# A change to a kernel

A Trainium2 kernel in Tile for eight cores. Each change is traced through the code before it is run; then its result is given, and at the end why.

## The inputs

From the reference program:

~~~python
kernel_name = 'mk_sandwich_d1_jaxref_r4_703b8e'
~~~

The reference program's inputs, by name, type and shape, before any split over the cores:

~~~text
L0_attn_u: bfloat16 [8, 2048, 256]
L0_attn_A_log: bfloat16 [64]
L0_attn_D: bfloat16 [256]
L0_attn_C_re: bfloat16 [256, 64]
L0_attn_C_im: bfloat16 [256, 64]
L0_attn_log_dt: bfloat16 [256]
L0_ffn_Wg: bfloat16 [8, 256]
L0_ffn_bg: bfloat16 [8]
L0_ffn_w1: bfloat16 [8, 512, 256]
L0_ffn_w2: bfloat16 [8, 256, 256]
~~~

## The kernel

This version passes the check below.

~~~python
import numpy as np
import concourse.bass as bass
import concourse.tile as tile
from concourse import mybir
from concourse.libnrt import PhysicalAddress, get_dma_mask_from_physical, logical_to_physical_core_id
F32 = mybir.dt.float32
F16 = mybir.dt.float16
BF16 = mybir.dt.bfloat16
ALU = mybir.AluOpType
ACTF = mybir.ActivationFunctionType
AX = mybir.AxisListType
PSUM = bass.MemoryType.PSUM
DRAM = bass.MemoryType.DRAM
GROUPS = [list(range(8))]
P = 128
NCH = 16
MC = 32
NS = 64
EPS = 1e-5
def to_root(arm):
    rank = arm.logical % 8
    phys = logical_to_physical_core_id(arm.logical - rank, arm.node_id_4, trn_type="TRN2")
    pa = PhysicalAddress.from_phys(phys)
    return rank, pa.pnc, pa.rid, get_dma_mask_from_physical(arm.pa.phys, phys)
def input_shard_spec():
    ax = ("core_a", "core_b", "hbm")
    return {
        "L0_attn_u": (ax, None, None),
        "L0_attn_D": (ax,),
        "L0_attn_C_re": (ax, None),
        "L0_attn_log_dt": (ax,),
        "L0_ffn_w1": (ax, None, None),
        "L0_ffn_w2": (ax, None, None),
    }
def kernel(tc, ins, outs):
    nc = tc.nc
    out = outs[0]
    u = ins["L0_attn_u"]
    V, S, G, T = nc.vector, nc.scalar, nc.gpsimd, nc.tensor
    from contextlib import ExitStack
    with ExitStack() as es:
        cp = es.enter_context(tc.tile_pool(name="const", bufs=1))
        big = es.enter_context(tc.tile_pool(name="big", bufs=1))
        sm = es.enter_context(tc.tile_pool(name="small", bufs=3))
        wk = es.enter_context(tc.tile_pool(name="work", bufs=3))
        cvs = ExitStack()
        cv = cvs.enter_context(tc.tile_pool(name="conv", bufs=1))
        CW = 128 + 255 + 129 + 1 + 128 + 256
        cst = np.zeros((P, CW), np.float16)
        cst[:, 0:128] = np.eye(P)
        cst[np.arange(P), 128 + 127 - np.arange(P)] = 1.0
        cst[:, 383:512] = np.arange(129)[None, :]
        cst[:, 512] = -(127.0 - np.arange(P))
        cst[0, 513] = 1.0
        cst[0, 641 : 641 + 64] = 1.0
        cst[0, 641 + 128 + 64 : 641 + 256] = 1.0
        cst_t = nc.inline_tensor(cst, name="c_all")
        c16 = cp.tile([P, CW], F16, name="c16")
        xt = big.tile([P, NCH, 256], BF16, name="xt")
        prow = cp.tile([1, 128], BF16, name="prow")
        cd = cp.tile([MC, 2, NS], BF16, name="cd")
        S.dma_start(out=prow[:, 0:64], in_=ins["L0_attn_A_log"][:].rearrange("(o m) -> o m", o=1))
        S.dma_start(out=prow[:, 64:96], in_=ins["L0_attn_log_dt"][:].rearrange("(o m) -> o m", o=1))
        nc.sync.dma_start(out=xt[:, 0:4, :], in_=u[0, 0:512, :].rearrange("(c p) d -> p c d", p=P))
        G.dma_start(out=c16[:], in_=cst_t[:, :])
        S.dma_start(
            out=cd[:], in_=ins["L0_attn_C_re"][:, :].unsqueeze(1).to_broadcast([MC, 2, NS])
        )
        S.dma_start(out=prow[:, 96:128], in_=ins["L0_attn_D"][:].rearrange("(o m) -> o m", o=1))
        for g in range(1, 4):
            nc.sync.dma_start(
                out=xt[:, 4 * g : 4 * g + 4, :],
                in_=u[0, 512 * g : 512 * (g + 1), :].rearrange("(c p) d -> p c d", p=P),
            )
        w1n = cp.tile([P, 4, 256], BF16, name="w1n")
        nc.sync.dma_start(out=w1n[:], in_=ins["L0_ffn_w1"][0].rearrange("(b p) d -> p b d", p=P))
        w2n = cp.tile([P, 2, 256], BF16, name="w2n")
        nc.sync.dma_start(out=w2n[:], in_=ins["L0_ffn_w2"][0].rearrange("(b p) k -> p b k", p=P))
        wgn = cp.tile([8, 256], BF16, name="wgn")
        nc.sync.dma_start(out=wgn[:], in_=ins["L0_ffn_Wg"][:, :])
        bgb = cp.tile([P, 8], BF16, name="bgb")
        nc.sync.dma_start(out=bgb[:], in_=ins["L0_ffn_bg"][:].partition_broadcast(P))
        S.preload_act_table_set("natural_log_exp_and_others")
        idh = c16[:, 0:128]
        jbig = c16[:, 128:383]
        iota = c16[:, 383:512]
        row0 = c16[0:1, 513:641]
        half = [c16[0:1, 641:769], c16[0:1, 769:897]]
        eps_t = cp.tile([P, 1], F32, name="eps_t")
        V.memset(eps_t[:], EPS)
        ones = cp.tile([1, P], BF16, name="ones")
        V.memset(ones[:], 1.0)
        E1 = cv.tile([P, 16, 2, P], F16, name="E1")
        Gz = cv.tile([P, 16, 2, P], F16, name="Gz")
        AQ = cv.tile([P, 16, 8, 16], F32, name="AQ")
        aq = cv.tile([P, 16], F32, name="aq")
        um = cv.tile([P, 8, 17, MC], F16, name="um")
        T0 = cv.tile([P, MC, P], F16, name="T0")
        cnz = cv.tile([P, 16, 2], F16, name="cnz")
        V.memset(um[:, :, 0, :], 0.0)
        V.memset(E1[:, :, 0, 64:128], 0.0)
        V.memset(E1[:, :, 1, 0:64], 0.0)
        V.memset(Gz[64:128, :, 0, :], 0.0)
        V.memset(Gz[0:64, :, 1, :], 0.0)
        V.memset(AQ[:, :, :, 0:1], 0.0)
        V.memset(cnz[:], 0.0)
        def ln_consts(stats, n, want_nmr=True):
            sme = sm.tile([P, n], F32, name="sme")
            V.tensor_tensor(sme[:], stats[:, :, 1], stats[:, :, 4], op=ALU.add)
            dme = sm.tile([P, n], F32, name="dme")
            V.tensor_tensor(dme[:], stats[:, :, 1], stats[:, :, 4], op=ALU.subtract)
            vs = sm.tile([P, n], F32, name="vs")
            V.tensor_tensor(vs[:], stats[:, :, 2], stats[:, :, 5], op=ALU.add)
            d2 = sm.tile([P, n], F32, name="d2")
            V.scalar_tensor_tensor(d2[:], dme[:], 0.25, dme[:], op0=ALU.mult, op1=ALU.mult)
            var = sm.tile([P, n], F32, name="var")
            V.scalar_tensor_tensor(var[:], vs[:], 1.0 / 256, d2[:], op0=ALU.mult, op1=ALU.add)
            return sme, var
        def rstd_act(var, n):
            lv = sm.tile([P, n], F32, name="lv")
            S.activation(lv[:], var[:], ACTF.Ln, bias=eps_t[:])
            rs = sm.tile([P, n], F32, name="rs")
            S.activation(rs[:], lv[:], ACTF.Exp, scale=-0.5)
            return rs
        MAGIC = float(0x5F3759DF)
        def rstd_dve(var, n):
            v = sm.tile([P, n], F32, name="nv")
            V.tensor_scalar(v[:], var[:], EPS, None, op0=ALU.add)
            y = sm.tile([P, n], F32, name="ny")
            V.tensor_scalar(
                y[:].bitcast(mybir.dt.int32), v[:].bitcast(mybir.dt.int32), -0.5, MAGIC, op0=ALU.mult, op1=ALU.add
            )
            for _ in range(3):
                a = sm.tile([P, n], F32, name="na")
                V.scalar_tensor_tensor(a[:], y[:], -0.5, y[:], op0=ALU.mult, op1=ALU.mult)
                b = sm.tile([P, n], F32, name="nb")
                V.tensor_tensor(b[:], a[:], v[:], op=ALU.mult)
                y2 = sm.tile([P, n], F32, name="ny")
                V.scalar_tensor_tensor(y2[:], b[:], 1.5, y[:], op0=ALU.add, op1=ALU.mult)
                y = y2
            return y
        def neg_mean_rstd(sme, rs, n):
            nm = sm.tile([P, n], F32, name="nm%d" % n)
            V.scalar_tensor_tensor(nm[:], sme[:], -0.5, rs[:], op0=ALU.mult, op1=ALU.mult)
            return nm
        ENG = mybir.EngineType
        ms = tc.manual_schedule(engines={ENG.PE, ENG.Activation, ENG.DVE})
        ms.__enter__()
        kp = cvs.enter_context(tc.tile_pool(name="kprep", bufs=1))
        kps_ = ExitStack()
        kpp = kps_.enter_context(tc.tile_pool(name="kps", bufs=1, space=PSUM))
        tpp = kps_.enter_context(tc.tile_pool(name="tpp", bufs=3, space=PSUM))
        pp = kpp.tile([P, 160], F32, name="pp")
        T.matmul(pp[:, 0:96], ones[:], prow[:, 0:96], start=True, stop=True)
        T.matmul(pp[0:64, 96:97], prow[:, 0:64], ones[:, 0:1], start=True, stop=True)
        T.matmul(pp[64:128, 96:97], prow[:, 0:64], ones[:, 0:1], start=True, stop=True)
        for h in range(2):
            T.matmul(
                pp[:, 97:113], half[h], prow[:, 64:96].rearrange("p (q h) -> p h q", h=2)[:, h, :],
                start=(h == 0), stop=(h == 1),
            )
        ep = kp.tile([P, 113], F32, name="ep")
        S.activation(ep[:], pp[:, 0:113], ACTF.Exp)
        lamb, dtb, lamc, dtp = ep[:, 0:64], ep[:, 64:96], ep[:, 96:97], ep[:, 97:113]
        neg = kp.tile([P, 1], F32, name="neg")
        G.tensor_copy(neg[:], c16[:, 512:513])
        idb = cp.tile([P, P], BF16, name="idb")
        G.tensor_copy(idb[:], idh)
        cwp = kpp.tile([P, MC + 16], BF16, name="cwp")
        ctp = cwp[:, 0:MC]
        T.transpose(ctp, cd[:].rearrange("m h n -> m (h n)"), idb[0:MC, 0:MC])
        nld = kp.tile([P, 16], F32, name="nld")
        Z = kp.tile([P, 16, 129], F32, name="Z")
        W = kp.tile([P, 16, 2, NS], F32, name="W")
        xs = cv.tile([P, 8, NCH, MC], F16, name="xs")
        wall = big.tile([P, 8, 1536], BF16, name="wall")
        wsrc = big.tile([P, 1536], BF16, name="wsrc")
        wps = kpp.tile([P, 12, P], BF16, name="wps")
        EX = kp.tile([P, 16, 129], F16, name="EX")
        kth = kp.tile([P, MC], F16, name="kth")
        wgT = cp.tile([P, 2, 8], F16, name="wgT")
        wgp = cwp[:, MC:].rearrange("p (h e) -> p h e", h=2)
        rs_, nm_, sv = {}, {}, {}
        def ln1_stats(g):
            st = sm.tile([P, 4, 6], F32, name="st1")
            for k in range(4):
                V.bn_stats(st[:, k, :], xt[:, 4 * g + k, :])
            sv[g] = ln_consts(st, 4)
        def ln1_rstd(g):
            rs_[g] = rstd_act(sv[g][1], 4)
        def ln1_nm(g):
            nm_[g] = neg_mean_rstd(sv[g][0], rs_[g], 4)
        def ln1_norm(g, k, eng):
            c = 4 * g + k
            dst = xs[:, :, c, :]
            src = xt[:, c, :].rearrange("p (s m) -> p s m", s=8)
            if eng == 0:
                V.tensor_scalar(dst, src, rs_[g][:, k : k + 1], nm_[g][:, k : k + 1], op0=ALU.mult, op1=ALU.add)
            else:
                S.activation(dst, src, ACTF.Identity, scale=rs_[g][:, k : k + 1], bias=nm_[g][:, k : k + 1])
        ln1_stats(0)
        ln1_rstd(0)
        V.tensor_scalar(nld[:], dtp, lamc, -1.0, op0=ALU.mult, op1=ALU.mult)
        G.tensor_tensor(
            Z[:],
            nld[:].unsqueeze(2).to_broadcast([P, 16, 129]),
            iota.unsqueeze(1).to_broadcast([P, 16, 129]),
            op=ALU.mult,
        )
        S.activation(aq[:], nld[:], ACTF.Exp, scale=128.0)
        ctv = ctp.rearrange("p (q h) -> p q h", h=2)
        V.tensor_copy(cnz[0:64, :, 0], ctv[0:64, :, 0])
        V.tensor_copy(cnz[64:128, :, 1], ctv[64:128, :, 1])
        ln1_stats(1)
        ln1_rstd(1)
        ln1_nm(0)
        ln1_norm(0, 0, 0)
        ln1_norm(0, 1, 0)
        ln1_norm(0, 2, 1)
        ln1_norm(0, 3, 1)
        G.tensor_tensor(
            W[:].rearrange("p q h n -> p (q h) n"),
            dtb.unsqueeze(2).to_broadcast([P, MC, NS]),
            lamb.unsqueeze(1).to_broadcast([P, MC, NS]),
            op=ALU.mult,
        )
        for h in range(2):
            for b in range(4):
                T.transpose(wps[:, 4 * h + b, :], w1n[:, b, 128 * h : 128 * h + 128], idb[:])
        for kb in range(2):
            for b in range(2):
                T.transpose(wps[:, 8 + 2 * kb + b, :], w2n[:, b, 128 * kb : 128 * kb + 128], idb[:])
        for h in range(2):
            T.transpose(wgp[:, h, :], wgn[:, 128 * h : 128 * h + 128], idb[0:8, 0:8])
        ln1_stats(2)
        ln1_rstd(2)
        ln1_nm(1)
        ln1_norm(1, 0, 0)
        ln1_norm(1, 1, 0)
        ln1_norm(1, 2, 1)
        ln1_norm(1, 3, 1)
        S.activation(EX[:, 0:8, :], Z[:, 0:8, :], ACTF.Exp)
        ln1_stats(3)
        ln1_rstd(3)
        ln1_nm(2)
        ln1_norm(2, 0, 0)
        ln1_norm(2, 1, 0)
        ln1_norm(2, 2, 0)
        ln1_norm(2, 3, 1)
        S.activation(EX[:, 8:16, :], Z[:, 8:16, :], ACTF.Exp)
        ln1_nm(3)
        ln1_norm(3, 0, 0)
        ln1_norm(3, 1, 0)
        ln1_norm(3, 2, 0)
        ln1_norm(3, 3, 1)
        kps = pp[:, 128:160]
        T.matmul(kps, row0, prow[:, 96:128], start=True, stop=False)
        for q in range(16):
            T.matmul(kps[:, 2 * q : 2 * q + 2], EX[:, q, 0:128], cnz[:, q, :], start=False, stop=(q == 15))
        V.tensor_copy(kth[:], kps)
        V.tensor_copy(wgT[:], wgp)
        S.activation(wsrc[:], wps[:].rearrange("p a b -> p (a b)"), ACTF.Copy)
        S.activation(E1[:, :, 0, 0:64], W[:, :, 0, :], ACTF.Exp, scale=neg[:])
        S.activation(E1[:, :, 1, 64:128], W[:, :, 1, :], ACTF.Exp, scale=neg[:])
        with tc.collective(replica_groups=GROUPS, shared_outs=[um[:], wall[:]], sems=2) as cx:
            i1 = cx.remote_dma_broadcast_einops(
                um[:, :, 1:17, :], xs[:], remote_sem=cx.sems[0], rearrange="R p S c m -> S p R c m"
            )
            i2 = cx.remote_dma_broadcast_einops(
                wall[:], wsrc[:], remote_sem=cx.sems[1], repeat="R p f -> S p R f"
            )
            cx.wait_inc(cx.sems[0], i1, acquire=[um[:]])
            cx.wait_inc(cx.sems[1], i2, acquire=[wall[:]])
        for q in range(16):
            G.tensor_copy(AQ[:, q, :, 1:16], aq[:, q : q + 1].unsqueeze(2).to_broadcast([P, 8, 15]))
        G.tensor_tensor(
            Gz[64:128, :, 1, :], EX[64:128, :, 1:129], cnz[64:128, :, 1:2].to_broadcast([64, 16, P]), op=ALU.mult
        )
        for ib in range(8):
            tps0 = tpp.tile([P, 16, MC], F32, name="tps0")
            for ii in range(16):
                i = 16 * ib + ii
                T.matmul(tps0[:, ii, :], jbig[:, 127 - i : 255 - i], kth[:], start=True, stop=True)
            dst = T0[:, :, 16 * ib : 16 * ib + 16].rearrange("p m i -> p i m")
            if ib % 2 == 0:
                V.tensor_copy(dst, tps0[:])
            else:
                S.activation(dst, tps0[:], ACTF.Copy)
            if ib == 4:
                V.tensor_tensor(
                    Gz[0:64, :, 0, :], EX[0:64, :, 1:129], cnz[0:64, :, 0:1].to_broadcast([64, 16, P]), op=ALU.mult
                )
        kps_.close()
        lands = {}
        for c0, n in [(12, 2), (14, 1), (15, 1)]:
            lands[c0] = big.tile([P, 8 * n * 256], BF16, name="land%d" % c0)
            G.memset(lands[c0][:].bitcast(F32), 0.0)
        ys = cv.tile([P, 2, 8, 8, MC], F16, name="ys")
        yr = big.tile([P, 2, 8, 8, MC], F16, name="yr")
        with tc.tile_pool(name="vps", bufs=2, space=PSUM) as vpp, tc.tile_pool(name="yps", bufs=5, space=PSUM) as ypp:
            vt, yt, xt_ = {}, {}, {}
            def conv_v(g):
                vt[g] = vpp.tile([P, 4, P], F32, name="vp")
                for k in range(4):
                    q = 4 * g + k
                    for h in range(2):
                        T.matmul(
                            vt[g][:, k, :], E1[:, q, h, :], um[:, :, 0:16, 2 * q + h], start=(h == 0), stop=(h == 1)
                        )
            def conv_scan(g):
                sx = xt_[g] = wk.tile([P, 4, P], F16, name="sx")
                V.tensor_tensor_scan(
                    sx[:].rearrange("p k t -> p (k t)"),
                    AQ[:, 4 * g : 4 * g + 4].rearrange("p k b c -> p (k b c)"),
                    vt[g][:].rearrange("p k t -> p (k t)"),
                    0.0,
                    op0=ALU.mult,
                    op1=ALU.add,
                )
            def conv_y(g):
                for j in range(2):
                    yp = ypp.tile([P, 4, P], F32, name="yp")
                    for kk in range(4):
                        q, h = 4 * g + 2 * j + kk // 2, kk % 2
                        T.matmul(yp[:, kk, :], T0[:, 2 * q + h, :], um[:, :, 1:17, 2 * q + h], start=True, stop=False)
                        T.matmul(yp[:, kk, :], Gz[:, q, h, :], xt_[g][:, q - 4 * g, :], start=False, stop=True)
                    m0 = 8 * g + 4 * j
                    for cf in range(2):
                        dst = ys[:, cf, :, :, m0 : m0 + 4].rearrange("p b c m -> p m b c")
                        ysrc = yp[:].rearrange("p m (b f c) -> p m b f c", b=8, f=2)[:, :, :, cf, :]
                        if j == 0 or g < 2 or cf == 0:
                            S.activation(dst, ysrc, ACTF.Copy)
                        else:
                            V.tensor_copy(dst, ysrc)
            conv_v(0)
            conv_scan(0)
            conv_v(1)
            conv_scan(1)
            conv_y(0)
            conv_v(2)
            conv_scan(2)
            conv_y(1)
            conv_v(3)
            conv_scan(3)
            conv_y(2)
            conv_y(3)
            with tc.collective(replica_groups=GROUPS, shared_outs=[yr[:]], sems=2) as cx:
                inc = [
                    cx.remote_dma_broadcast_einops(
                        yr[:, pc], ys[:, pc], remote_sem=cx.sems[pc], rearrange="R p S c m -> S p R c m"
                    )
                    for pc in range(2)
                ]
                for pc in range(2):
                    cx.wait_inc(cx.sems[pc], inc[pc], acquire=[yr[:, pc]])
        cvs.close()
        late = es.enter_context(tc.tile_pool(name="late", bufs=1))
        t1 = late.tile([P, NCH, 256], F32, name="t1")
        xT = late.tile([P, 2, 2048], F16, name="xT")
        mine = late.tile([P, NCH, 256], BF16, name="mine")
        cres = cp.tile([P, NCH], F32, name="cres")
        ce = cp.tile([P, NCH, 8], F32, name="ce")
        mh = cp.tile([P, 16], F32, name="mh")
        G.memset(mh[:], -0.5)
        bgt = cp.tile([P, 8], F32, name="bgt")
        V.scalar_tensor_tensor(bgt[:], iota[:, 0:8], -1e-6, bgb[:], op0=ALU.mult, op1=ALU.add)
        ms.__exit__(None, None, None)
        evp = es.enter_context(tc.tile_pool(name="evp", bufs=2))
        hps = es.enter_context(tc.tile_pool(name="hps", bufs=2, space=PSUM))
        ops_ = es.enter_context(tc.tile_pool(name="ops", bufs=2, space=PSUM))
        tps = es.enter_context(tc.tile_pool(name="tps", bufs=1, space=PSUM))
        def stats_(src, n, fast=False):
            st = sm.tile([P, n, 6], F32, name="st%d" % n)
            for k in range(n):
                V.bn_stats(st[:, k, :], src(k))
                yield
            dme = sm.tile([P, n], F32, name="dme%d" % n)
            V.tensor_tensor(dme[:], st[:, :, 1], st[:, :, 4], op=ALU.subtract)
            vs = sm.tile([P, n], F32, name="vs%d" % n)
            V.scalar_tensor_tensor(vs[:], st[:, :, 2], 256.0 * EPS, st[:, :, 5], op0=ALU.add, op1=ALU.add)
            sme = sm.tile([P, n], F32, name="sme%d" % n)
            V.tensor_tensor(sme[:], st[:, :, 1], st[:, :, 4], op=ALU.add)
            yield
            d2 = sm.tile([P, n], F32, name="d2%d" % n)
            V.scalar_tensor_tensor(d2[:], dme[:], 0.25, dme[:], op0=ALU.mult, op1=ALU.mult)
            yield
            var = sm.tile([P, n], F32, name="var%d" % n)
            V.scalar_tensor_tensor(var[:], vs[:], 1.0 / 256, d2[:], op0=ALU.mult, op1=ALU.add)
            rs = sm.tile([P, n], F32, name="rs%d" % n)
            G.tensor_tensor(rs[:], var[:], mh[:, 0:n], op=ALU.pow)
            for _ in range(0 if fast else 4):
                yield
            return sme, rs
        busy = []
        def stage(c0, n, fast):
            sme, rs = yield from stats_(lambda k: yr[:, (c0 + k) // 8, :, (c0 + k) % 8, :], n, fast)
            for k in range(n):
                c = c0 + k
                V.scalar_tensor_tensor(
                    t1[:, c, :].rearrange("p (r m) -> p r m", r=8),
                    yr[:, c // 8, :, c % 8, :],
                    rs[:, k : k + 1],
                    xt[:, c, :].rearrange("p (r m) -> p r m", r=8),
                    op0=ALU.mult,
                    op1=ALU.add,
                )
                yield
            V.scalar_tensor_tensor(cres[:, c0 : c0 + n], sme[:], -0.5, rs[:], op0=ALU.mult, op1=ALU.mult)
            sme, rs = yield from stats_(lambda k: t1[:, c0 + k, :], n, fast)
            nm = neg_mean_rstd(sme, rs, n)
            yield
            xn = wk.tile([P, 4, 256], F16, name="xn")
            for k in range(n):
                if fast and k % 2:
                    V.tensor_scalar(
                        xn[:, k, :], t1[:, c0 + k, :], rs[:, k : k + 1], nm[:, k : k + 1], op0=ALU.mult, op1=ALU.add
                    )
                else:
                    S.activation(
                        xn[:, k, :], t1[:, c0 + k, :], ACTF.Identity, scale=rs[:, k : k + 1], bias=nm[:, k : k + 1]
                    )
                yield
            for _ in range(3):
                yield
            while busy:
                yield
            busy.append(c0)
            tp = tps.tile([P, 2, 512], F16, name="tp")
            for k in range(n):
                for h in range(2):
                    T.transpose(tp[:, h, 128 * k : 128 * k + 128], xn[:, k, 128 * h : 128 * h + 128], idh)
            for _ in range(3):
                yield
            for h in range(2):
                dst = xT[:, h, 128 * c0 : 128 * (c0 + n)]
                if fast and h:
                    V.tensor_copy(dst, tp[:, h, 0 : 128 * n])
                else:
                    S.activation(dst, tp[:, h, 0 : 128 * n], ACTF.Copy)
                yield
            for _ in range(2):
                yield
            lg = tps.tile([P, 4, 8], F32, name="lg")
            for k in range(n):
                for h in range(2):
                    T.matmul(
                        lg[:, k, :], xT[:, h, 128 * (c0 + k) : 128 * (c0 + k) + 128], wgT[:, h, :],
                        start=(h == 0), stop=(h == 1),
                    )
            for _ in range(3):
                yield
            sh = [P, n, 8]
            tg = "_%d" % n
            l1 = sm.tile(sh, F32, name="l1" + tg)
            V.tensor_tensor(l1[:], lg[:, 0:n, :], bgt[:].unsqueeze(1).to_broadcast(sh), op=ALU.add)
            busy.pop()
            yield
            m1 = sm.tile([P, n], F32, name="m1" + tg)
            V.tensor_reduce(m1[:], l1[:], axis=AX.X, op=ALU.max)
            yield
            top = sm.tile(sh, F32, name="top" + tg)
            V.tensor_tensor(top[:], l1[:], m1[:].unsqueeze(2).to_broadcast(sh), op=ALU.is_equal)
            yield
            l2 = sm.tile(sh, F32, name="l2" + tg)
            V.scalar_tensor_tensor(l2[:], top[:], -1e30, l1[:], op0=ALU.mult, op1=ALU.add)
            yield
            m2 = sm.tile([P, n], F32, name="m2" + tg)
            V.tensor_reduce(m2[:], l2[:], axis=AX.X, op=ALU.max)
            yield
            df = sm.tile([P, n], F32, name="df" + tg)
            V.tensor_tensor(df[:], m1[:], m2[:], op=ALU.subtract)
            th = sm.tile([P, n], F32, name="th" + tg)
            S.activation(th[:], df[:], ACTF.Tanh, scale=0.5)
            yield
            both = sm.tile(sh, F32, name="both" + tg)
            V.tensor_tensor(both[:], l1[:], m2[:].unsqueeze(2).to_broadcast(sh), op=ALU.is_ge)
            yield
            p2 = sm.tile([P, n], F32, name="p2" + tg)
            V.tensor_scalar(p2[:], th[:], -0.5, 0.5, op0=ALU.mult, op1=ALU.add)
            V.tensor_tensor(top[:], top[:], th[:].unsqueeze(2).to_broadcast(sh), op=ALU.mult)
            yield
            V.tensor_tensor(both[:], both[:], p2[:].unsqueeze(2).to_broadcast(sh), op=ALU.mult)
            yield
            V.tensor_tensor(ce[:, c0 : c0 + n, :], both[:], top[:], op=ALU.add)
            yield
        def finish(c0, n, acc, last):
            sme, rs = yield from stats_(lambda k: acc[:, k, :], n, last)
            nm = neg_mean_rstd(sme, rs, n)
            bb = sm.tile([P, n], F32, name="bb%d" % n)
            V.tensor_tensor(bb[:], nm[:], cres[:, c0 : c0 + n], op=ALU.add)
            yield
            for k in range(n):
                ob = wk.tile([P, 256], F32, name="ob")
                S.activation(ob[:], acc[:, k, :], ACTF.Identity, scale=rs[:, k : k + 1], bias=bb[:, k : k + 1])
                (V if n < 4 else G).tensor_tensor(mine[:, c0 + k, :], ob[:], t1[:, c0 + k, :], op=ALU.add)
                yield
            if c0 in lands:
                land = lands[c0]
                every = land[:].rearrange("p (r c d) -> p r c d", r=8, c=n)
                first = not tail
                if first:
                    scope = tc.collective(
                        replica_groups=GROUPS, shared_outs=[t_[:] for t_ in lands.values()], sems=len(lands),
                    )
                    tail.append((scope, scope.__enter__()))
                cx = tail[0][1]
                sem = cx.sems[list(lands).index(c0)]
                for arm in tc.SwitchCoreId([mybir.EngineType.Pool], n=256):
                    rank, pid, rid, mask = to_root(arm)
                    cx.remote_dma(
                        every[:, rank], mine[:, c0 : c0 + n, :],
                        remote_sem=sem, pid=pid, routing_id=rid, dma_engine_mask=mask,
                    )
                    if rank == 0:
                        peers = [
                            get_dma_mask_from_physical(
                                logical_to_physical_core_id(arm.logical + r, arm.node_id_4, trn_type="TRN2"),
                                arm.pa.phys,
                            )
                            for r in range(8)
                        ]
                        cx.wait_inc(sem, sum(bin(m).count("1") for m in peers), acquire=[land[:]])
                if last:
                    tail[0][0].__exit__(None, None, None)
            else:
                every = evp.tile([P, 8, n, 256], BF16, name="every%d" % n)
                with tc.collective(replica_groups=GROUPS, shared_outs=[every[:]], sems=1) as cx:
                    i1 = cx.remote_dma_broadcast_einops(
                        every[:], mine[:, c0 : c0 + n, :], remote_sem=cx.sems[0], repeat="R p c d -> S p R c d"
                    )
                    cx.wait_inc(cx.sems[0], i1, acquire=[every[:]])
            nb = 8 if n > 1 else 4
            for k in range(n):
                for b in range(0, 8, nb):
                    nc.sync.dma_start(
                        out=out[b : b + nb, 128 * (c0 + k) : 128 * (c0 + k + 1), :].rearrange("b p d -> p b d"),
                        in_=every[:, b : b + nb, k, :],
                    )
            yield
        tail, side = [], []
        def pull(n):
            for _ in range(n):
                for w in side[:2]:
                    if next(w, 0) == 0:
                        side.remove(w)
        def drain(w):
            while w in side:
                pull(1)
            for _ in w:
                pass
        accs, at = {}, {}
        def w1_step(grp, e):
            c0, n = grp
            nt = 128 * n
            xg = xT[:, :, 128 * c0 : 128 * c0 + nt]
            w1e = wall[:, e, 0:1024].rearrange("p (h f) -> p h f", h=2)
            a = at[(grp, e)] = wk.tile([P, 2, 512], F16, name="a")
            nb = 1 if n == 4 else 2
            for b0 in range(0, 2, nb):
                gp = hps.tile([P, 512], F32, name="gp")
                up = hps.tile([P, 512], F32, name="up")
                for o, dst in ((0, gp), (256, up)):
                    for b in range(b0, b0 + nb):
                        for h in range(2):
                            T.matmul(
                                dst[:, nt * (b - b0) : nt * (b - b0) + nt],
                                w1e[:, h, o + 128 * b : o + 128 * b + 128], xg[:, h, :],
                                start=(h == 0), stop=(h == 1),
                            )
                sg = wk.tile([P, 512], F16, name="sg")
                S.activation(sg[:, 0 : nb * nt], gp[:, 0 : nb * nt], ACTF.Silu)
                V.tensor_tensor(
                    a[:, b0 : b0 + nb, 0:nt],
                    sg[:, 0 : nb * nt].rearrange("p (b t) -> p b t", b=nb),
                    up[:, 0 : nb * nt].rearrange("p (b t) -> p b t", b=nb),
                    op=ALU.mult,
                )
                pull(1)
        def w2_step(grp, e):
            c0, n = grp
            w2e = wall[:, e, 1024:1536].rearrange("p (k d) -> p k d", k=2)
            a = at.pop((grp, e))
            if e == 0:
                accs[grp] = wk.tile([P, n, 256], F32, name="acc%d" % n)
            acc = accs[grp]
            for k0 in range(0, n, 2):
                op = ops_.tile([P, 2, 256], F32, name="op")
                for k in range(k0, min(k0 + 2, n)):
                    for kb in range(2):
                        T.matmul(
                            op[:, k - k0, :], a[:, kb, 128 * k : 128 * k + 128], w2e[:, kb, :],
                            start=(kb == 0), stop=(kb == 1),
                        )
                for k in range(k0, min(k0 + 2, n)):
                    cs = ce[:, c0 + k, e : e + 1]
                    src = op[:, k - k0, :]
                    if k % 2 == 1:
                        if e == 0:
                            S.activation(acc[:, k, :], src, ACTF.Copy, scale=cs)
                        else:
                            oc = wk.tile([P, 256], F32, name="oc")
                            S.activation(oc[:], src, ACTF.Copy, scale=cs)
                            G.tensor_tensor(acc[:, k, :], acc[:, k, :], oc[:], op=ALU.add)
                    elif e == 0:
                        V.tensor_scalar(acc[:, k, :], src, cs, None, op0=ALU.mult)
                    else:
                        V.scalar_tensor_tensor(acc[:, k, :], src, cs, acc[:, k, :], op0=ALU.mult, op1=ALU.add)
                    pull(1)
        ms = tc.manual_schedule(engines={ENG.SP})
        ms.__enter__()
        groups = [(0, 2), (2, 2), (4, 4), (8, 4), (12, 2), (14, 1), (15, 1)]
        units = [(0, 2), (2, 2), (4, 4), (8, 4), (12, 4)]
        stages = [stage(*un, i == 0) for i, un in enumerate(units)]
        drain(stages[0])
        side.extend(stages[1:])
        prev = None
        def second(grp, e):
            w2_step(grp, e)
            if e == 7:
                side.insert(0, finish(*grp, accs.pop(grp), grp == groups[-1]))
        for grp in groups:
            while units and units[0][0] < grp[0] + grp[1]:
                units.pop(0)
                drain(stages.pop(0))
            for e in range(8):
                w1_step(grp, e)
                if prev is not None:
                    second(*prev)
                prev = (grp, e)
        second(*prev)
        while side:
            drain(side[0])
        ms.__exit__(None, None, None)
~~~

## The check

Each version is built for the chip and then run in the instruction-level simulator with its race detector on. The run must end, and the outputs must be finite and agree with the reference within bounds. A version can fail by a data race, a semaphore race, a deadlock, NaN or inf, wrong values, a read of memory that it has not written, or a refusal by the build. The simulator fills memory that was never written with NaN and refuses most reads of bytes that still belong to an earlier tile. Tile gives a tile its slot at its first write; tiles of one tag take their slots in the order in which the code first writes them, while other ready work may be reordered; a deadlock over slots is found when the kernel is built. The race detector takes semaphore waits and drains, with what follows from them, as order. Queue order serves between TensorE's matmuls and transposes, except in the row-tile case below; on another engine it does not order a compute instruction's write after an earlier compute instruction's read, whatever the distance. It also counts as data races, when nothing orders them, two engines on one PSUM bank and 32-partition quadrant, reads included; two matmuls from different row tiles of one tiling mode into one bank and quadrant; and two Pool instructions in which different Q7 cores both read or both write the same 16 partitions, the cores being counted from each operand's start partition. A wait on an engine's compute instruction covers its earlier compute instructions. Most reads of SBUF or PSUM bytes last written under another tensor's name are refused, padding included.

## Change 1, to the kernel above

~~~diff
--- before.py
+++ after.py
@@ -45,7 +45,7 @@
         wk = es.enter_context(tc.tile_pool(name="work", bufs=3))
         cvs = ExitStack()
         cv = cvs.enter_context(tc.tile_pool(name="conv", bufs=1))
-        CW = 128 + 255 + 129 + 1 + 128 + 256
+        CW = 128 + 255 + 129 + 1 + 128 + 256 + 128
         cst = np.zeros((P, CW), np.float16)
         cst[:, 0:128] = np.eye(P)
         cst[np.arange(P), 128 + 127 - np.arange(P)] = 1.0
@@ -54,6 +54,7 @@
         cst[0, 513] = 1.0
         cst[0, 641 : 641 + 64] = 1.0
         cst[0, 641 + 128 + 64 : 641 + 256] = 1.0
+        cst[:, 897:1025] = np.triu(np.ones((P, P)), 1)
         cst_t = nc.inline_tensor(cst, name="c_all")
         c16 = cp.tile([P, CW], F16, name="c16")
         xt = big.tile([P, NCH, 256], BF16, name="xt")
@@ -86,6 +87,19 @@
         iota = c16[:, 383:512]
         row0 = c16[0:1, 513:641]
         half = [c16[0:1, 641:769], c16[0:1, 769:897]]
+        tri = c16[:, 897:1025]
+        S0, SN = 8, 8
+        NT = 16 + 7
+        dp = es.enter_context(tc.tile_pool(name="dram", bufs=1, space=DRAM))
+        xg = dp.tile([NT * P, 256], F16, name="xg")
+        og = dp.tile([NT * P, 256], BF16, name="og")
+        zt = cp.tile([P, 256], F16, name="zt")
+        V.memset(zt[:], 0.0)
+        nc.sync.dma_start(
+            out=xg[:].rearrange("(t p) d -> p t d", p=P), in_=zt[:].unsqueeze(1).to_broadcast([P, NT, 256])
+        )
+        ones16 = cp.tile([P, P], F16, name="ones16")
+        V.memset(ones16[:], 1.0)
         eps_t = cp.tile([P, 1], F32, name="eps_t")
         V.memset(eps_t[:], EPS)
         ones = cp.tile([1, P], BF16, name="ones")
@@ -292,7 +306,7 @@
                 )
         kps_.close()
         lands = {}
-        for c0, n in [(12, 2), (14, 1), (15, 1)]:
+        for c0, n in [(4, 2), (6, 1), (7, 1)]:
             lands[c0] = big.tile([P, 8 * n * 256], BF16, name="land%d" % c0)
             G.memset(lands[c0][:].bitcast(F32), 0.0)
         ys = cv.tile([P, 2, 8, 8, MC], F16, name="ys")
@@ -359,6 +373,11 @@
         xT = late.tile([P, 2, 2048], F16, name="xT")
         mine = late.tile([P, NCH, 256], BF16, name="mine")
         cres = cp.tile([P, NCH], F32, name="cres")
+        xnS = late.tile([P, SN, 256], F16, name="xnS")
+        topS = late.tile([P, SN, 8], F16, name="topS")
+        secS = late.tile([P, SN, 8], F16, name="secS")
+        bothS = late.tile([P, SN, 8], F16, name="bothS")
+        pw = late.tile([P, 2, SN], F32, name="pw")
         ce = cp.tile([P, NCH, 8], F32, name="ce")
         mh = cp.tile([P, 16], F32, name="mh")
         G.memset(mh[:], -0.5)
@@ -409,7 +428,9 @@
             sme, rs = yield from stats_(lambda k: t1[:, c0 + k, :], n, fast)
             nm = neg_mean_rstd(sme, rs, n)
             yield
-            xn = wk.tile([P, 4, 256], F16, name="xn")
+            sparse = c0 >= S0
+            s0 = c0 - S0
+            xn = xnS[:, s0 : s0 + n, :] if sparse else wk.tile([P, 4, 256], F16, name="xn")
             for k in range(n):
                 if fast and k % 2:
                     V.tensor_scalar(
@@ -458,7 +479,7 @@
             m1 = sm.tile([P, n], F32, name="m1" + tg)
             V.tensor_reduce(m1[:], l1[:], axis=AX.X, op=ALU.max)
             yield
-            top = sm.tile(sh, F32, name="top" + tg)
+            top = topS[:, s0 : s0 + n] if sparse else sm.tile(sh, F16, name="top" + tg)
             V.tensor_tensor(top[:], l1[:], m1[:].unsqueeze(2).to_broadcast(sh), op=ALU.is_equal)
             yield
             l2 = sm.tile(sh, F32, name="l2" + tg)
@@ -472,16 +493,24 @@
             th = sm.tile([P, n], F32, name="th" + tg)
             S.activation(th[:], df[:], ACTF.Tanh, scale=0.5)
             yield
-            both = sm.tile(sh, F32, name="both" + tg)
+            both = bothS[:, s0 : s0 + n] if sparse else sm.tile(sh, F16, name="both" + tg)
             V.tensor_tensor(both[:], l1[:], m2[:].unsqueeze(2).to_broadcast(sh), op=ALU.is_ge)
             yield
+            if sparse:
+                V.tensor_tensor(secS[:, s0 : s0 + n], both[:], top[:], op=ALU.subtract)
+                V.tensor_scalar(pw[:, 0, s0 : s0 + n], th[:], 0.5, 0.5, op0=ALU.mult, op1=ALU.add)
+                V.tensor_scalar(pw[:, 1, s0 : s0 + n], th[:], -0.5, 0.5, op0=ALU.mult, op1=ALU.add)
+                yield
+                return
             p2 = sm.tile([P, n], F32, name="p2" + tg)
             V.tensor_scalar(p2[:], th[:], -0.5, 0.5, op0=ALU.mult, op1=ALU.add)
-            V.tensor_tensor(top[:], top[:], th[:].unsqueeze(2).to_broadcast(sh), op=ALU.mult)
-            yield
-            V.tensor_tensor(both[:], both[:], p2[:].unsqueeze(2).to_broadcast(sh), op=ALU.mult)
-            yield
-            V.tensor_tensor(ce[:, c0 : c0 + n, :], both[:], top[:], op=ALU.add)
+            wt = sm.tile(sh, F32, name="wt" + tg)
+            V.tensor_tensor(wt[:], top[:], th[:].unsqueeze(2).to_broadcast(sh), op=ALU.mult)
+            yield
+            wb = sm.tile(sh, F32, name="wb" + tg)
+            V.tensor_tensor(wb[:], both[:], p2[:].unsqueeze(2).to_broadcast(sh), op=ALU.mult)
+            yield
+            V.tensor_tensor(ce[:, c0 : c0 + n, :], wb[:], wt[:], op=ALU.add)
             yield
         def finish(c0, n, acc, last):
             sme, rs = yield from stats_(lambda k: acc[:, k, :], n, last)
@@ -492,7 +521,7 @@
             for k in range(n):
                 ob = wk.tile([P, 256], F32, name="ob")
                 S.activation(ob[:], acc[:, k, :], ACTF.Identity, scale=rs[:, k : k + 1], bias=bb[:, k : k + 1])
-                (V if n < 4 else G).tensor_tensor(mine[:, c0 + k, :], ob[:], t1[:, c0 + k, :], op=ALU.add)
+                V.tensor_tensor(mine[:, c0 + k, :], ob[:], t1[:, c0 + k, :], op=ALU.add)
                 yield
             if c0 in lands:
                 land = lands[c0]
@@ -594,7 +623,7 @@
                 for k in range(k0, min(k0 + 2, n)):
                     cs = ce[:, c0 + k, e : e + 1]
                     src = op[:, k - k0, :]
-                    if k % 2 == 1:
+                    if k % 2 == 1 and OFFLOAD:
                         if e == 0:
                             S.activation(acc[:, k, :], src, ACTF.Copy, scale=cs)
                         else:
@@ -606,28 +635,159 @@
                     else:
                         V.scalar_tensor_tensor(acc[:, k, :], src, cs, acc[:, k, :], op0=ALU.mult, op1=ALU.add)
                     pull(1)
-        ms = tc.manual_schedule(engines={ENG.SP})
-        ms.__enter__()
-        groups = [(0, 2), (2, 2), (4, 4), (8, 4), (12, 2), (14, 1), (15, 1)]
-        units = [(0, 2), (2, 2), (4, 4), (8, 4), (12, 4)]
-        stages = [stage(*un, i == 0) for i, un in enumerate(units)]
-        drain(stages[0])
-        side.extend(stages[1:])
-        prev = None
-        def second(grp, e):
+        OFFLOAD = False
+        idx = late.tile([P, 2, SN], mybir.dt.uint32, name="idx")
+        tex = late.tile([1, NT], mybir.dt.int32, name="tex")
+        k128 = cp.tile([P, 8], F32, name="k128")
+        V.tensor_scalar(k128[:], iota[:, 0:8], 128.0, None, op0=ALU.mult)
+        one8 = cp.tile([P, 8], F32, name="one8")
+        V.memset(one8[:], 1.0)
+        def route():
+            rt = tps.tile([P, SN + 1, 8], F32, name="rt")
+            T.matmul(rt[:, 0:SN, :], tri, bothS[:], start=True, stop=False)
+            for c in range(SN - 1):
+                T.matmul(
+                    rt[:, c + 1 : SN, :], ones16[:], bothS[:, c, :].unsqueeze(1).to_broadcast([P, SN - 1 - c, 8]),
+                    start=False, stop=(c == SN - 2),
+                )
+            for c in range(SN):
+                T.matmul(rt[:, SN, :], ones16[:], bothS[:, c, :], start=(c == 0), stop=(c == SN - 1))
+            cnt = late.tile([P, 8], F32, name="cnt")
+            V.tensor_copy(cnt[:], rt[:, SN, :])
+            gt = late.tile([P, 8, 8], F32, name="gt")
+            V.tensor_tensor(
+                gt[:], cnt[:].unsqueeze(2).to_broadcast([P, 8, 8]), k128[:].unsqueeze(1).to_broadcast([P, 8, 8]),
+                op=ALU.is_gt,
+            )
+            nt = late.tile([P, 8], F32, name="nt")
+            V.tensor_reduce(nt[:], gt[:], axis=AX.X, op=ALU.add)
+            incl = late.tile([P, 8], F32, name="incl")
+            V.tensor_tensor_scan(incl[:], one8[:], nt[:], 0.0, op0=ALU.mult, op1=ALU.add)
+            base = late.tile([P, 8], F32, name="base")
+            V.tensor_tensor(base[:], incl[:], nt[:], op=ALU.subtract)
+            pa = late.tile([P, SN, 8], F32, name="pa")
+            V.scalar_tensor_tensor(
+                pa[:], base[:].unsqueeze(1).to_broadcast([P, SN, 8]), 128.0, rt[:, 0:SN, :], op0=ALU.mult, op1=ALU.add
+            )
+            pos = late.tile([P, 2, SN], F32, name="pos")
+            for j, sel in enumerate((topS, secS)):
+                pj = late.tile([P, SN, 8], F32, name="pj%d" % j)
+                V.tensor_tensor(pj[:], pa[:], sel[:], op=ALU.mult)
+                V.tensor_reduce(pos[:, j, :], pj[:], axis=AX.X, op=ALU.add)
+            V.tensor_scalar(idx[:], pos[:], float(NT * P - 1), None, op0=ALU.min)
+            ge = late.tile([1, NT, 8], F32, name="ge")
+            V.tensor_tensor(
+                ge[:], iota[0:1, 0:NT].unsqueeze(2).to_broadcast([1, NT, 8]),
+                incl[0:1, :].unsqueeze(1).to_broadcast([1, NT, 8]), op=ALU.is_ge,
+            )
+            te = late.tile([1, NT], F32, name="te")
+            V.tensor_reduce(te[:], ge[:], axis=AX.X, op=ALU.add)
+            V.tensor_scalar(tex[:], te[:], 7.0, None, op0=ALU.min)
+        sent = []
+        def scatter():
+            for c in range(SN):
+                for j in range(2):
+                    i_ = G.indirect_dma_start(
+                        out=xg[:, :], out_offset=bass.IndirectOffsetOnAxis(ap=idx[:, j, c : c + 1], axis=0),
+                        in_=xnS[:, c, :], in_offset=None,
+                    )
+                    for o_ in sent:
+                        tc.declare_no_dep(i_.ins, o_.ins, reason="the slots of two assignments differ")
+                    sent.append(i_)
+        def ffn_pair(t0):
+            n = min(2, NT - t0)
+            xl = wk.tile([P, 2, 256], F16, name="xl")
+            nc.sync.dma_start(
+                out=xl[:, 0:n, :], in_=xg[P * t0 : P * (t0 + n), :].rearrange("(t p) d -> p t d", p=P)
+            )
+            tp = tps.tile([P, 2, 512], F16, name="tp")
+            for t in range(n):
+                for h in range(2):
+                    T.transpose(tp[:, h, 128 * t : 128 * t + 128], xl[:, t, 128 * h : 128 * h + 128], idh)
+            xst = wk.tile([P, 2, 256], F16, name="xst")
+            S.activation(xst[:, :, 0 : 128 * n], tp[:, :, 0 : 128 * n], ACTF.Copy)
+            gp = hps.tile([P, 512], F32, name="gp")
+            up = hps.tile([P, 512], F32, name="up")
+            for o, dst in ((0, gp), (256, up)):
+                for b in range(2):
+                    for t in range(n):
+                        for h in range(2):
+                            w = wall[:, bass.ds(ex[t0 + t], 1), 512 * h + o + 128 * b : 512 * h + o + 128 * b + 128]
+                            T.matmul(
+                                dst[:, 128 * (n * b + t) : 128 * (n * b + t) + 128],
+                                w.rearrange("p a f -> p (a f)"), xst[:, h, 128 * t : 128 * t + 128],
+                                start=(h == 0), stop=(h == 1),
+                            )
+            sg = wk.tile([P, 512], F16, name="sg")
+            S.activation(sg[:, 0 : 256 * n], gp[:, 0 : 256 * n], ACTF.Silu)
+            a = wk.tile([P, 512], F16, name="as")
+            V.tensor_tensor(a[:, 0 : 256 * n], sg[:, 0 : 256 * n], up[:, 0 : 256 * n], op=ALU.mult)
+            op = ops_.tile([P, 2, 256], F32, name="op")
+            for t in range(n):
+                for kb in range(2):
+                    w = wall[:, bass.ds(ex[t0 + t], 1), 1024 + 256 * kb : 1280 + 256 * kb]
+                    T.matmul(
+                        op[:, t, :], a[:, 128 * (n * kb + t) : 128 * (n * kb + t) + 128],
+                        w.rearrange("p a f -> p (a f)"), start=(kb == 0), stop=(kb == 1),
+                    )
+            os_ = wk.tile([P, 2, 256], BF16, name="os")
+            if t0 % 4:
+                S.activation(os_[:, 0:n], op[:, 0:n], ACTF.Copy)
+            else:
+                V.tensor_copy(os_[:, 0:n], op[:, 0:n])
+            nc.sync.dma_start(
+                out=og[P * t0 : P * (t0 + n), :].rearrange("(t p) d -> p t d", p=P), in_=os_[:, 0:n, :]
+            )
+        def combine(c0, n):
+            s0 = c0 - S0
+            acc = wk.tile([P, n, 256], F32, name="acc%d" % n)
+            for k in range(n):
+                oj = wk.tile([P, 2, 256], BF16, name="oj")
+                for j in range(2):
+                    G.indirect_dma_start(
+                        out=oj[:, j, :], out_offset=None, in_=og[:, :],
+                        in_offset=bass.IndirectOffsetOnAxis(ap=idx[:, j, s0 + k : s0 + k + 1], axis=0),
+                    )
+                S.activation(acc[:, k, :], oj[:, 0, :], ACTF.Copy, scale=pw[:, 0, s0 + k : s0 + k + 1])
+                V.scalar_tensor_tensor(
+                    acc[:, k, :], oj[:, 1, :], pw[:, 1, s0 + k : s0 + k + 1], acc[:, k, :], op0=ALU.mult, op1=ALU.add
+                )
+                yield
+            yield from finish(c0, n, acc, False)
+        prev = []
+        def dense(grp, last=False):
+            for e in range(8):
+                w1_step(grp, e)
+                if prev:
+                    second(*prev.pop())
+                prev.append((grp, e, last))
+        def second(grp, e, last):
             w2_step(grp, e)
             if e == 7:
-                side.insert(0, finish(*grp, accs.pop(grp), grp == groups[-1]))
-        for grp in groups:
-            while units and units[0][0] < grp[0] + grp[1]:
-                units.pop(0)
-                drain(stages.pop(0))
-            for e in range(8):
-                w1_step(grp, e)
-                if prev is not None:
-                    second(*prev)
-                prev = (grp, e)
-        second(*prev)
+                side.insert(0, finish(*grp, accs.pop(grp), last))
+        drain(stage(0, 2, True))
+        drain(stage(8, 4, False))
+        drain(stage(12, 4, False))
+        route()
+        scatter()
+        _, ex = nc.values_load_multi_w_load_instructions(
+            tex[0:1, :], engines=[ENG.PE], min_val=0, max_val=7,
+            skip_runtime_bounds_check_because="the expert of a tile is clamped to 0..7",
+        )
+        later = [stage(2, 2, False), stage(4, 4, False)]
+        side.extend(later)
+        dense((0, 2))
+        drain(later[0])
+        dense((2, 2))
+        for t0 in range(0, NT, 2):
+            ffn_pair(t0)
+            pull(4)
+        drain(later[1])
+        side.append(combine(8, 4))
+        side.append(combine(12, 4))
+        dense((4, 2))
+        dense((6, 1))
+        dense((7, 1), True)
+        second(*prev.pop())
         while side:
             drain(side[0])
-        ms.__exit__(None, None, None)
~~~

### Trace

1. Hunks in order.
 - `CW` grows from 897 to 1025 columns; `cst[:, 897:1025]` holds a strict upper triangle.
 - New names `tri`, `S0, SN = 8, 8`, `NT = 23`; DRAM tiles `xg` and `og`; SBUF tiles `zt` and `ones16`; a zero-fill DMA into `xg`.
 - `lands` moves from chunks 12, 14, 15 to 4, 6, 7, with the same sizes.
 - The late pool gains `xnS`, `topS`, `secS`, `bothS`, `pw`.
 - `stage` gets a sparse branch for c0 >= 8; `top` and `both` become F16, and `wt` and `wb` are new small tags.
 - `finish` adds on V only; `OFFLOAD` switches off the ScalarE path.
 - The tail is replaced by `route`, `scatter`, `ffn_pair`, `combine` and `dense`, without manual scheduling of SP. New tags include `rt` in pool `tps`, and `xl`, `xst`, `as`, `os`, `oj` in pool `wk`.

2. Constants. The old last column block is `cst[0, 641+128+64 : 641+256]`, ending at 897, so the triangle starts exactly after it. `np.triu(...,1)` has k<m set. As lhsT it gives, at output row m, the sum over k<m: an exclusive prefix. That is the rank wanted by `route`.

3. Is `NT` enough? Eight chunks of 128 tokens with two experts each give 2048 assignments, or 16 full tiles, and at most 7 further partial tiles: 23. The last slot is 23*128-1 = 2943, which is the clamp. `iota[0:1, 0:NT]` has 129 columns available. The index range holds.

4. Accumulation in `rt`. The first matmul, `rt[:, 0:SN, :]` with start=True, clears the bank and writes 64 columns. The c=0 trip adds to rows 1..7, c=3 to rows 4..7, c=6 to row 7. The count group then starts in `rt[:, SN, :]`, columns 64..71, with start=True at c=0. That clears the bits of the whole bank, but the prefix group has finished and its data stay, as the Trainium skill's PSUM page states that only bits are cleared. Values hold.

5. Where does `rt` live? `rt = tps.tile([P, SN + 1, 8], F32, name="rt")` is a new tag in `tps`, opened with `bufs=1, space=PSUM`. It needs 9*8*4 = 288 bytes, but a PSUM slot is padded to one bank. The open PSUM pools at that point are these.
 - `hps`, bufs=2: `gp` [P,512] F32 = 2048 bytes and `up` the same, so 2*2 = 4 banks.
 - `ops_`, bufs=2: `op` [P,2,256] F32 = 2048 bytes, so 2 banks.
 - `tps`, bufs=1: `tp` [P,2,512] F16 = 2048 bytes, 1 bank; `lg` [P,4,8] F32, padded, 1 bank.
 The old total is 4+2+2 = 8 banks. The Trainium skill's PSUM page gives 8 banks of 2 KiB per partition, so the old code used them all. With `rt` the total is 9 banks, 18432 bytes against 16384.

6. Could an earlier pool or tag give a bank back? `kps_.close()` comes before the convolution, and `vps`/`yps` end with their `with` block, so they count for nothing in the sum of 8. `hps`, `ops_` and `tps` are entered on `es` and remain open to the end. `ffn_pair` reuses `tp`, `gp`, `up` and `op` under the same shapes and adds no bank, and removes none. `lg` is still made by the stages that run after `route()` (`later`), and its name differs from `rt`, so the two share no slot. The ninth bank has no place.

7. SBUF, roughly. `big` holds xt 8, wall 24, wsrc 3, yr 8 and lands 16 KiB: 59. `wk` at three buffers holds sx 1, xn 2, a 2, sg 1, ob 1, acc4 4, acc2 2, acc1 1 KiB, then xl, xst, as, os, oj at 1 KiB each: 19*3 = 57. `evp` has every2 8 and every4 16 at two buffers: 48. `late` has t1 16, xT 8, mine 8, xnS 4 and more than 1 KiB of small ones: over 37. These come to about 201 KiB. `const` holds c16 at 2050 bytes, w1n 2048, w2n 1024, zt 512, idb, ones16, prow, cd and more: about 8 KiB. The `small` pool has several dozen tags in three buffers, several KiB. The total is about 209 KiB or above, against about 208 KiB usable. So this sum is also at or past the limit; it is not totalled to the byte because the PSUM count already decides.

8. Remaining places, briefly. `scatter` declares no dependence among its sixteen DMAs; their rows differ, since each assignment has its own rank within its expert and `base` is tile-aligned. The zero fill is still a tracked writer of `xg`. `ones16` and `zt` are memset before use. GpSimd touches only SBUF and DRAM here.

9. `bass.ds(ex[t0 + t], 1)` reads `wall` at a PE register bounded 0..7, and `tex` is clamped by `ALU.min` at 7, which also covers unused tail tiles. `og` is written by all 23 tiles, t0 = 0, 2, ..., 22 with n=1 at the end, before `combine` gathers. In that last trip `tp[:, :, 0:128]` is what the copy reads, so nothing unwritten is read.

10. Weighing. The routing arithmetic and the data flow hold as printed. The ninth PSUM bank occurs on every schedule and before anything runs, with SBUF tight beside it. The forecast is that the build refuses the kernel for lack of PSUM space when `rt` is given its place.

Verdict before the run: the build refuses it (chance of passing: 6 in 100).

### Result

The version was refused by the build.

~~~text
ValueError: Not enough space for pool "kprep" with 20.71875 kb per partition, max_allocated=0 in MemoryType.SB. There was 19.71875 kb per partition left
Pool allocated at kernel.py:187
~~~

## Trying a fix

The message says that `kprep`, at 20.71875 KiB, exceeds the 19.71875 KiB left beside `const`, `big`, `small`, `work` and `conv`: 1 KiB short. Step 7 added up the later phase instead. The change set it off with `xl`, `xst`, `as`, `os`, `oj` (1 KiB each, three buffers) and about 1 KiB of constants. Recounted, `late` and `evp` need 88672 bytes against 78176, so 10496 must go there too. `xl` can take the `sx` slots, finished with the convolution, and `oj` the `os` slots: 6144 bytes in both phases. `w1n`, `w2n`, `wgn` and `wsrc`, 6656 bytes, are read only before `cvs.close()` and belong in `conv`. Step 5's ninth PSUM bank is also real; `rt` fits a `gp` slot, whose tag has two banks.

~~~diff
--- before.py
+++ after.py
@@ -74,9 +74,9 @@
                 in_=u[0, 512 * g : 512 * (g + 1), :].rearrange("(c p) d -> p c d", p=P),
             )
-        w1n = cp.tile([P, 4, 256], BF16, name="w1n")
+        w1n = cv.tile([P, 4, 256], BF16, name="w1n")
         nc.sync.dma_start(out=w1n[:], in_=ins["L0_ffn_w1"][0].rearrange("(b p) d -> p b d", p=P))
-        w2n = cp.tile([P, 2, 256], BF16, name="w2n")
+        w2n = cv.tile([P, 2, 256], BF16, name="w2n")
         nc.sync.dma_start(out=w2n[:], in_=ins["L0_ffn_w2"][0].rearrange("(b p) k -> p b k", p=P))
-        wgn = cp.tile([8, 256], BF16, name="wgn")
+        wgn = cv.tile([8, 256], BF16, name="wgn")
         nc.sync.dma_start(out=wgn[:], in_=ins["L0_ffn_Wg"][:, :])
         bgb = cp.tile([P, 8], BF16, name="bgb")
@@ -189,5 +189,5 @@
         xs = cv.tile([P, 8, NCH, MC], F16, name="xs")
         wall = big.tile([P, 8, 1536], BF16, name="wall")
-        wsrc = big.tile([P, 1536], BF16, name="wsrc")
+        wsrc = cv.tile([P, 1536], BF16, name="wsrc")
         wps = kpp.tile([P, 12, P], BF16, name="wps")
         EX = kp.tile([P, 16, 129], F16, name="EX")
@@ -644,5 +644,5 @@
         V.memset(one8[:], 1.0)
         def route():
-            rt = tps.tile([P, SN + 1, 8], F32, name="rt")
+            rt = hps.tile([P, 512], F32, name="gp")[:, 0 : 8 * (SN + 1)].rearrange("p (c e) -> p c e", e=8)
             T.matmul(rt[:, 0:SN, :], tri, bothS[:], start=True, stop=False)
             for c in range(SN - 1):
@@ -697,5 +697,5 @@
         def ffn_pair(t0):
             n = min(2, NT - t0)
-            xl = wk.tile([P, 2, 256], F16, name="xl")
+            xl = wk.tile([P, 2, 256], F16, name="sx")
             nc.sync.dma_start(
                 out=xl[:, 0:n, :], in_=xg[P * t0 : P * (t0 + n), :].rearrange("(t p) d -> p t d", p=P)
@@ -743,5 +743,5 @@
             acc = wk.tile([P, n, 256], F32, name="acc%d" % n)
             for k in range(n):
-                oj = wk.tile([P, 2, 256], BF16, name="oj")
+                oj = wk.tile([P, 2, 256], BF16, name="os")
                 for j in range(2):
                     G.indirect_dma_start(
~~~

`kprep` gains 6144 bytes where 1024 were missing. The later phase saves 12800 where 10496 were missing, leaving about 2.3 KiB. PSUM returns to eight banks. The shared tags are used in phases that follow one another, so a slot deadlock is unlikely. The risk lies in what the refusal hid: registers on the TensorE queue, the indirect DMAs and their declared independence, and the collectives' order. Chance of passing: 57 in 100.

The patched version passed the check.

The run confirms that the seven edits together fit and that no race or deadlock follows; the patched version was not run on a chip. The patch cures the space fault and keeps the sparse routing. It gives up separate slots for `xl` and `oj`, and `rt` may delay a `gp` tile. `rt` could share `lg` instead, widened to nine rows. No run tested the late-phase shortfall or the ninth bank alone.

## Why change 1 failed

Pools open together must fit one partition; the message states this, and the tile sizes come from the code. A pool reserves its buffers for every tag from the moment it is opened, so tags first written late also count early. Before the change `kprep` found about 33.3 KiB left by recount: `OFFLOAD = False` returned the 3 KiB of `oc`, against 15 KiB of new `wk` tags and about 1 KiB of constants.

On a chip. The build refuses this version, so no program exists and nothing reaches a chip.

The trace in hindsight. Right outcome, wrong cause. Step 5 decided it; its count of nine banks is correct, but the build stopped earlier, at `kprep`. Step 10 is false in "refuses the kernel for lack of PSUM space when `rt` is given its place"; the refusal was for SBUF. Step 7 is false in "the PSUM count already decides". Its 57 KiB for `wk` recounts correctly, but it summed only the late phase, with `evp` and `late`, and not the early one, where conv (56.625 KiB) and `kprep` stand beside that same `wk`. The result settles that the early phase overflows. That the late phase overflows too rests on the recount; the run shows only that the patched version fits.

To carry over. When a change adds tags to a pool opened early, add up every phase in which that pool is open, here conv with `kprep` as well as the late pools, because the new tags occupy space before their first use.
